# A change to a kernel

A Trainium2 kernel in raw Bass. Each change is traced through the code before it is run; then its result is given, and at the end why.

## The inputs

From the reference program:

~~~python
kernel_name = 'mk_adj_preln_d4_adj_r2_cf9ea5'
~~~

The reference program's inputs, by name, type and shape:

~~~text
x: float32 [8, 2048, 64]
adj: float32 [8, 2048, 2048]
L0_gnn_U: float32 [2048, 16]
L0_gnn_w_scale: float32 []
L1_gnn_W: float32 [64, 64]
L1_gnn_a: float32 [128, 1]
L2_gnn_W1: float32 [64, 64]
L2_gnn_b1: float32 [64]
L2_gnn_W2: float32 [64, 64]
L2_gnn_b2: float32 [64]
L2_gnn_W_ih: float32 [192, 64]
L2_gnn_b_ih: float32 [192]
L2_gnn_W_hh: float32 [192, 64]
L2_gnn_b_hh: float32 [192]
L3_gnn_gamma: float32 [64]
L3_gnn_beta: float32 [64]
L3_gnn_W: float32 [64, 64]
L3_gnn_b: float32 [64]
~~~

## The kernel

This version passes the check below. Parts that the changes do not touch are left out, as marked.

~~~python
from contextlib import ExitStack
import concourse.bass as bass
from concourse import mybir
ALU = mybir.AluOpType
ACT = mybir.ActivationFunctionType
AX = mybir.AxisListType.X
F32 = mybir.dt.float32
F16 = mybir.dt.float16
BF16 = mybir.dt.bfloat16
I32 = mybir.dt.int32
P = 128
CB = 4
MAT_SCALE = 1024.0
VEC_SCALE = 64.0
UNSCALE = 1.0 / (MAT_SCALE * VEC_SCALE)
ATT_SCALE = 1024.0
RING = 5
WARM = (68, 36, 10, 24)
FIN = 4
LEAD = 1
LATE = 3
STEEP = float(2 ** 40)
LN_EPS = 1e-5
BN_EPS = 1e-5
DEG_EPS = 1e-12
RSQRT_STEPS = 11
LN_STEPS = 6 + RSQRT_STEPS
U_SCALE = 16.0
W_SCALE = 256.0
class Chain:
    def __init__(self, eng, sem, base):
        self.eng, self.sem, self.base, self.n = eng, sem, base, 0
    def do(self, ins):
        ins.then_inc(self.sem, 1)
        self.n += 1
    def settle(self, back=0):
        self.eng.wait_ge(self.sem, self.base + (self.n - back))
    def link(self, ins):
        self.do(ins)
        self.settle()
def rsqrt(ch, eng, y, x, t):
    yi = y.bitcast(I32)
    ch.link(eng.tensor_scalar(t.bitcast(I32), x.bitcast(I32), 1, None, ALU.logical_shift_right))
    ch.link(eng.tensor_scalar(yi, t.bitcast(I32), -1.0, 1597463007.0, ALU.mult, ALU.add))
    for _ in range(3):
        ch.link(eng.scalar_tensor_tensor(out=t, in0=y, scalar=-0.5, in1=y, op0=ALU.mult, op1=ALU.mult))
        ch.link(eng.tensor_tensor(t, t, x, ALU.mult))
        ch.link(eng.scalar_tensor_tensor(out=y, in0=t, scalar=1.5, in1=y, op0=ALU.add, op1=ALU.mult))
def gnn_kernel(nc, x, adj, U, w_scale, L1W, L1a, W1, b1, W2, b2, W_ih, b_ih, W_hh, b_hh,
               gamma, beta, L3W, L3b, out, xs, vs):
    B, N, C = x.shape
    R = U.shape[1]
    NB = N // P
    NQ = NB // CB
    D = C + 1
    UK = 3 * R
    chunks = [(n, k) for n in range(NB) for k in range(n // CB + 1)]
    NCH = len(chunks)
    first_chunk = [chunks.index((n, 0)) for n in range(NB)]
    off_diag = [min(CB, n - CB * k) for n, k in chunks]
    up_index = [sum(1 for c in off_diag[:i] if c > 0) for i in range(NCH)]
    NUP = sum(1 for c in off_diag if c > 0)
    UPS = ((NUP + 1) // 2, NUP // 2)
    TCH = NB * NQ
# ... lines 65 to 69 left out
    with ctx:
        def sb(name, shape, dt):
            return ctx.enter_context(nc.sbuf_tensor(name, shape, dt))
        def sem(name):
            return ctx.enter_context(nc.semaphore(name))
        mat = sb("mat", [P, NB, NB, 2, P], F16)
        rows = sb("rows", [P, 2, N], F32)
        cols = sb("cols", [P, 2, NB, P], F32)
        s1row = cols[:, 0, :, :].rearrange("p i c -> p (i c)")
        m1T = s1row
        h_att = s1row[:, 0:NB * C].rearrange("p (i c) -> p i c", c=C)
        h_sq = s1row[:, NB * C:2 * NB * C].rearrange("p (i c) -> p i c", c=C)
        c16 = cols[:, 1, :, :].rearrange("p i c -> p (i c)").bitcast(F16)
        hs = c16[:, 0:NB * P].rearrange("p (i c) -> p i c", c=P)
        hT = c16[:, NB * P:2 * NB * P]
        u_nat = cols[:, 0, :, :].rearrange("p i c -> p (i c)").bitcast(F16)[:, 0:2 * NB * UK] \
            .rearrange("p (o i c) -> p o i c", o=2, i=NB)
        cat = sb("cat", [P, NB, 2 * C + 1], F32)
        h = cat[:, :, C:2 * C]
        h1 = cat[:, :, C:2 * C + 1]
        xt = sb("xt", [P, NB, C], F32)
        vec = sb("vec", [P, NB, 2 * D], F16)
        vec_d = sb("vec_d", [P, NB, 2 * D], F16)
        u_st = vec_d[:, :, :].rearrange("p i c -> p (i c)")[0:UK, 0:N]
        vout = vec_d[:, :, :].bitcast(F32)
        tmp = sb("tmp", [P, NB, D], F32)
        scr = sb("scr", [P, 6 * 512], F32)
        a_sum_b = scr[:, 0:1024].rearrange("p (s n) -> p s n", s=2)
        s_sig_b = scr[:, 1024:2048].rearrange("p (s n) -> p s n", s=2)
        k_f32_b = scr[:, 2048:3072].rearrange("p (s n) -> p s n", s=2)
        half = scr[:, :].bitcast(F16).rearrange("p (s n) -> p s n", n=512)
        pos_b, neg_b = half[:, 0:RING, :], half[:, RING:2 * RING, :]
        t_rz = scr[:, 0:512].rearrange("p (i c) -> p i c", i=CB)
        t_pre = scr[:, 512:768].rearrange("p (i c) -> p i c", i=CB)
        t_n = scr[:, 768:1024].rearrange("p (i c) -> p i c", i=CB)
        t_w = scr[:, 1024:1280].rearrange("p (i c) -> p i c", i=CB)
        msum = scr[:, 1280:1280 + CB * D].rearrange("p (i c) -> p i c", i=CB)
        catT = scr[:, 1600:1600 + CB * P]
        yred = sb("yred", [P, 2, 8 * D], F32)
        u_mv = yred[:, :, :].rearrange("p a c -> p (a c)").bitcast(F16)[0:UK, 0:N]
        nsum = yred[:, 0, :].rearrange("p (s c) -> p s c", c=D)
        nwt = yred[:, 1, :].rearrange("p (s c) -> p s c", c=D)
        yq = sb("yq", [P, CB, C], F32)
        rsum = sb("rsum", [P, NB, NQ], F32)
        st = sb("st", [P, 8, NB], F32)
        mean, var, deg, rstd, dinv, tn, dscale, sqd = (st[:, i, :] for i in range(8))
        var_deg, roots, root_tmp = (st[:, i:i + 2, :].rearrange("p t i -> p (t i)") for i in (1, 3, 5))
        coef = sb("coef", [P, 4, NB], F32)
        s2st = sb("s2st", [P, NB], F32)
        small = sb("small", [P, 4], F32)
        wsc = sb("wsc", [P, 1], F32)
        ident = sb("ident", [P, P], F32)
        ident16 = sb("ident16", [P, P], F16)
        zeros16 = sb("zeros16", [P, P], F16)
        ones16 = sb("ones16", [P, P], F16)
        onesf = sb("onesf", [P, P], F32)
        wa_hi = sb("wa_hi", [P, C + 2], F16)
# ... lines 127 to 143 left out
        e_last = yred[0:1, 0, 2 * C:2 * C + D]
        a12 = scr[0:C, 0:2]
        g_rz = scr[:, 128:256]
        g_n = scr[:, 256:384]
        bih = scr[0:C, 384:384 + 3 * C]
        bhh = scr[0:C, 576:576 + 3 * C]
        bsum = scr[0:C, 768:1024]
        bhi = scr[0:C, 1024:1152].bitcast(F16)
        blo = scr[0:C, 1152:1280].bitcast(F16)
        waT = scr[0:C, 1280:1280 + P]
        wa = scr[:, 1408:1408 + C + 2]
        wa_s = scr[:, 1480:1480 + C + 2]
        w1s = scr[:, 1552:1552 + C]
        fold = yred[0:C, 0, 0:D]
        fmat = mat[:, :, :, :, :].rearrange("p j i s c -> p (j i s c)").bitcast(F32)
        fin_v = [fmat[:, t * NB * D:(t + 1) * NB * D].rearrange("p (i c) -> p i c", c=D) for t in range(FIN)]
        fin_x = [fmat[:, FIN * NB * D + t * NB * C:FIN * NB * D + (t + 1) * NB * C]
                 .rearrange("p (i c) -> p i c", c=C) for t in range(FIN)]
        fin_vt = [scr[:, 0:512], scr[:, 512:1024]]
        fin_r = [scr[:, 1024:1280], scr[:, 1280:1536]]
        fin_y = [scr[:, 1536:1792], scr[:, 1792:2048]]
        t_elu = scr[:, 2816:2816 + CB * C].rearrange("p (i c) -> p i c", c=C)
        tp = ctx.enter_context(nc.psum_tensor("tp", [P, 2, 512], F32))
        acc = [ctx.enter_context(nc.psum_tensor(f"acc{i}", [P, 3, 512], F32)) for i in range(2)]
        def t_bank(c, wide):
            return (tp[:, 0, :], tp[:, 1, :], acc[0][:, 2, :], acc[1][:, 2, :])[c % (4 if wide else 2)]
# ... lines 170 to 192 left out
        kup_done = [sem(f"kup_done{i}") for i in range(2)]
        deg_done, deg_read, dh_done, v0_hi, v0_done, y_done, y_read, x1_done = (
            sem(n) for n in ("deg_done", "deg_read", "dh_done", "v0_hi", "v0_done", "y_done", "y_read", "x1_done"))
        ln0_step, h0_ready, deg_step, y_step, v_step, f_step = (
            sem(n) for n in ("ln0_step", "h0_ready", "deg_step", "y_step", "v_step", "f_step"))
        a2t_done, ahi_done, alo_done = (sem(n) for n in ("a2t_done", "ahi_done", "alo_done"))
        h_ready, ht_t, ht_cp, wh_mm, s1_mm, s1_cp, mx_in, mx_t, mx_r, mx_b = (sem(n) for n in (
            "h_ready", "ht_t", "ht_cp", "wh_mm", "s1_mm", "s1_cp", "mx_in", "mx_t", "mx_r", "mx_b"))
        nb_done, wh_read, hatt_ready, hs_hi, hs_lo, p_step = (sem(n) for n in (
            "nb_done", "wh_read", "hatt_ready", "hs_hi", "hs_lo", "p_step"))
        sq_done, v3_step = sem("sq_done"), sem("v3_step")
        coef_in, coef_done, bw_ready, bw_hi, b_ready, g1_done, g2_pool, g2_dve, pos_done, g_used = (sem(n) for n in (
            "coef_in", "coef_done", "bw_ready", "bw_hi", "b_ready", "g1_done", "g2_pool", "g2_dve", "pos_done", "g_used"))
        acc_done, acc_read, elu_in, elu_exp, m1_mm, m1_cp, m_mm, m_sum, v_hi, v_ready = (sem(n) for n in (
            "acc_done", "acc_read", "elu_in", "elu_exp", "m1_mm", "m1_cp", "m_mm", "m_sum", "v_hi", "v_ready"))
        msg_in, msg_done, cat_t, cat_cp, gate_mm, rz_done, pre_done, n_done, gru_done = (sem(n) for n in (
            "msg_in", "msg_done", "cat_t", "cat_cp", "gate_mm", "rz_done", "pre_done", "n_done", "gru_done"))
        x3_ready, m3_in, v3_done = sem("x3_ready"), sem("m3_in"), sem("v3_done")
        f_mm, f_vt, f_vtcp, f_out, f_relu, f_y, f_add = (sem(n) for n in (
            "f_mm", "f_vt", "f_vtcp", "f_out", "f_relu", "f_y", "f_add"))
        def known(b, k):
            return isinstance(b, int) and b * NCH + k <= 0
        def pool_g2(g):
            return g - g // 3
        POOL_G2 = pool_g2(TCH)
        PREP_AT = (8, 16, 24, 32, 38)
        HT_AT = 13
        block = ctx.enter_context(nc.Block())
        W_DMAS = 19
        SET_POOL, SET_IDENT, SET_WAT, SET_WA, SET_DVE = 10, 1, 16, 27, 29
        DEG_STEPS, V_STEPS = 3 + RSQRT_STEPS, 124
        F_SUMS, F_FOLD, F_ALL = 1, 21, 22
        @block.sync
        def _(sp):
            sp.dma_start(tmp[:, :, 0:R], U.rearrange("(i p) r -> p i r", p=P)).then_inc(w_in, 16)
            sp.dma_start(wsc[:, :], w_scale.partition_broadcast(P)).then_inc(w_in, 16)
            for o in (0, C):
                sp.dma_start(wa[o:o + C, 0:C], L1W).then_inc(w_in, 16)
                sp.dma_start(w1s[o:o + C, :], W1).then_inc(w_in, 16)
            for t in range(2):
                sp.dma_start(a12[:, t:t + 1], L1a[C * t:C * t + C, :]).then_inc(w_in, 16)
            sp.dma_start(w2s[:, :], W2).then_inc(w_in, 16)
            sp.dma_start(b1s[:, :], b1.rearrange("(c o) -> c o", o=1)).then_inc(w_in, 16)
            sp.dma_start(b2s[:, :], b2.partition_broadcast(P)).then_inc(w_in, 16)
            sp.dma_start(g_rz[:, 0:C], W_ih[0:2 * C, :]).then_inc(w_in, 16)
            sp.dma_start(g_rz[:, C:2 * C], W_hh[0:2 * C, :]).then_inc(w_in, 16)
            sp.wait_ge(set_pool, 1)
            sp.dma_start(g_n[0:C, 0:C], W_ih[2 * C:3 * C, :]).then_inc(w_in, 16)
            sp.dma_start(g_n[C:2 * C, C:2 * C], W_hh[2 * C:3 * C, :]).then_inc(w_in, 16)
            sp.dma_start(bih, b_ih.partition_broadcast(C)).then_inc(w_in, 16)
# ... lines 243 to 245 left out
            def load_step(b, n, first):
                s = n % 2
                if not (first and n < 2):
                    back = first_chunk[n - 1] if n >= 2 else first_chunk[NB - 1] - NCH if n == 0 else 0
                    sp.wait_ge(asum_done, b * NCH + back)
                sp.dma_start(rows[:, s, 0:(n + 1) * P], adj_rows[b, n, :, 0:(n + 1) * P]).then_inc(row_in[s], 16)
                if n > 0:
                    if first and n == 1:
                        sp.wait_ge(set_dve, SET_DVE)
                    sp.dma_start(cols[:, s, 0:n, :], adj_cols[b, :, 0:n, n * P:(n + 1) * P]).then_inc(col_in[s], 16)
            def load_residual(b):
                sp.dma_start(xt[:, :, :], xv[b]).then_inc(xr_in, 16)
            def store_x1(b):
                sp.wait_ge(x1_done, b * NQ + NQ)
                sp.dma_start(xs[b], xt[:, :, :]).then_inc(x1_out, 16)
                sp.wait_ge(x1_out, b * 16 + 16)
# ... lines 262 to 265 left out
            with sp.Fori(1, B) as b:
                for n in range(NB):
                    load_step(b, n, False)
                    if n == 1:
                        sp.wait_ge(v0_done, b)
                        sp.dma_start(h, xv[b]).then_inc(x0_in, 16)
                store_x1(b - 1)
                load_residual(b)
            def load_row(b, i, first):
                s = i % 2
                if first and i < 2:
                    sp.wait_ge(asum_done, B * NCH)
                else:
                    sp.wait_ge(a2t_done, b * TCH + NQ * (i - 1))
                sp.dma_start(rows[:, s, :], adj_rows[b, i]).then_inc(arow_in[s], 16)
            def store_x3(b):
                sp.wait_ge(gru_done, b * NQ + NQ)
                sp.dma_start(xs[b], xt[:, :, :]).then_inc(x3_out, 16)
            def store_v(b):
                sp.wait_ge(v3_done, b * NQ + NQ)
                sp.dma_start(vs[b], vout).then_inc(v3_out, 16)
# ... lines 287 to 306 left out
            def load_final(t, s):
                sp.dma_start(fin_v[s], vs[t * FIN + s]).then_inc(fin_in[s], 16)
                sp.dma_start(fin_x[s], xs[t * FIN + s]).then_inc(fin_in[s], 16)
            def store_final(t, s):
                sp.wait_ge(f_add, t * (FIN * NQ) + (s + 1) * NQ)
                sp.dma_start(outv[t * FIN + s], fin_x[s]).then_inc(fin_out[s], 16)
# ... lines 313 to 325 left out
        USES = NB // 2
        def row_landed(eng, b, n):
            eng.wait_ge(row_in[n % 2], b * (16 * USES) + 16 * (n // 2 + 1))
        def col_landed(eng, b, n):
            uses, use = (USES - 1, n // 2) if n % 2 == 0 else (USES, n // 2 + 1)
            eng.wait_ge(col_in[n % 2], b * (16 * uses) + 16 * use)
        @block.tensor
        def _(pe):
# ... lines 334 to 348 left out
            def k_step(b, n, late, beside=None):
                for k in range(n // CB + 1):
                    ck = first_chunk[n] + k
                    m0, m1 = CB * k, min(CB * k + CB, n + 1)
                    if k == 0:
                        row_landed(pe, b, n)
# ... lines 355 to 390 left out
            def finish_k(b, late):
                while late:
                    upper(b, late.pop(0))
                pe.matmul(deg_ps, zeros16[:, :], zeros16[:, 0:NB], start=False, stop=True,
                          skip_group_check=True).then_inc(deg_done, 1)
            def y_block(b, i, part=None):
                if part is not None and part > 0:
                    pass
                elif i == 0:
                    pe.wait_ge(v0_done, b + 1)
                    for o in range(2):
                        pe.wait_ge(kup_done[o], b * UPS[o] + UPS[o])
# ... lines 403 to 417 left out
                def products(ck):
                    for i in range(NB):
                        if ck == min(first_chunk[i] + LEAD - 1, NCH - 1):
                            y_block(b - 1, i)
# ... lines 422 to 440 left out
            def vec_part(a, o, i, js):
                for j in js:
                    pe.matmul(a[:, o:o + 2 * D], mat[:, j, i, 0, :], vec[:, j, :],
                              start=(j == 0), stop=False, skip_group_check=True)
                    ins = pe.matmul(a[:, o:o + D], mat[:, j, i, 1, :], vec[:, j, 0:D],
                                    start=False, stop=(j == NB - 1), skip_group_check=True)
                return ins
            def h_transposed(b, layer):
                use = b * 2 + (layer - 1)
                for half in range(2):
                    pe.wait_ge(hs_lo, use * 2 + (half + 1))
                    for i in range(8):
                        ins = pe.transpose(hT_ps[layer - 1][half][:, i * P:(i + 1) * P], hs[:, 8 * half + i, :], ident16[:, :])
                    ins.then_inc(ht_t, 1)
            def stay_warm(bank, n):
                for _ in range(n):
                    pe.matmul(bank, zeros16[:, :], hT[:, 0:512], start=True, stop=True)
            def split_product(dst, hT_part, w_hi, w_lo, h_stationary):
                for part, w, rows_ in ((0, w_hi, P), (1, w_lo, C)):
                    a, v = (hT_part, w) if h_stationary else (w, hT_part)
                    ins = pe.matmul(dst, a[0:rows_], v[0:rows_], start=(part == 0), stop=(part == 1))
                return ins
# ... lines 463 to 537 left out
            def cat_transposed(b, q):
                pe.wait_ge(msg_done, b * NQ + (q + 1))
                for i in range(CB):
                    ins = pe.transpose(tp[:, q % 2, i * P:(i + 1) * P], cat[:, CB * q + i, 0:2 * C], ident[:, :])
                ins.then_inc(cat_t, 1)
            def gates(b, q):
                pe.wait_ge(cat_cp, b * NQ + (q + 1))
                if q >= 1:
                    pe.wait_ge(pre_done, b * NQ + q)
                for i in range(CB):
                    g = gate_ps[i // 2][:, i % 2, :]
                    pe.matmul(g, catT[:, i * P:(i + 1) * P], wcat[:, :], start=True, stop=False)
                    ins = pe.matmul(g, ones16[0:C, :], bias2[:, :], start=False, stop=True)
                ins.then_inc(gate_mm, 1)
            def layer3(b, follow):
                pe.wait_ge(acc_read, b * (3 * NQ) + NQ + (NQ - 1))
                stay_warm(acc[0][:, 0, :], WARM[1])
                pe.wait_ge(v_ready, b * 4 + 4)
                def block_part(i, k):
                    q = i // CB
                    if q >= 2 and i % CB == 0 and k == 0:
                        pe.wait_ge(acc_read, b * (3 * NQ) + 2 * NQ + (q - 1))
                    ins = vec_part(acc[q % 2][:, (i % CB) // 2, :], (i % 2) * 2 * D, i, range(CB * k, CB * k + CB))
                    if i % CB == CB - 1 and k == NQ - 1:
                        ins.then_inc(acc_done, 1)
# ... lines 563 to 591 left out
            def final_transposed(t, c):
                s, q = c // NQ, c % NQ
                if q == 0:
                    pe.wait_ge(fin_in[s], t * 32 + 32)
                for i in range(CB):
                    ins = pe.transpose(tp[0:D, c % 2, i * P:(i + 1) * P], fin_v[s][:, CB * q + i, :], ident[:, :])
                ins.then_inc(f_vt, 1)
            stay_warm(acc[0][:, 0, :], WARM[3])
            with pe.Fori(0, B // FIN) as t:
                final_transposed(t, 0)
# ... lines 602 to 613 left out
        def _(act):
            def k_sig(b, ck):
                w = (min(CB, chunks[ck][0] + 1 - CB * chunks[ck][1])) * P
                act.wait_ge(slog_done, b * NCH + (ck + 1))
                if not known(b, ck - 1):
                    act.wait_ge(kf_done, b * NCH + (ck - 1))
                act.activation(s_sig_b[:, ck % 2, 0:w], s_ps[:, ck % 2, 0:w], ACT.Sigmoid,
                               scale=1.0 / (U_SCALE * U_SCALE)).then_inc(sig_done, 1)
            def k_hi(b, ck):
                n, k = chunks[ck]
                m0, m1 = CB * k, min(CB * k + CB, n + 1)
                act.wait_ge(kf_done, b * NCH + (ck + 1))
                if not isinstance(b, int):
                    act.wait_ge(y_done, (b - 1) * NB + (n + 1))
                act.activation(mat[:, n, m0:m1, 0, :],
                               k_f32_b[:, ck % 2, 0:(m1 - m0) * P].rearrange("p (i c) -> p i c", c=P),
                               ACT.Copy).then_inc(khi_done, 1)
            def k_up(b, ck):
                n, k = chunks[ck]
                off, u = off_diag[ck], up_index[ck]
                if off <= 0 or u % 2 == 1:
                    return
                act.wait_ge(kup_t, b * NUP + (u + 1))
                act.activation(mat[:, CB * k:CB * k + off, n, :, :],
                               k_ps[u % 2][:, 0:off * 2 * P].rearrange("p (m s c) -> p m s c", s=2, c=P),
                               ACT.Copy).then_inc(kup_done[0], 1)
            def k_batch(b):
                for ck in range(NCH + LATE + 1):
                    if ck < NCH:
                        k_sig(b, ck)
                    if ck >= LATE + 1:
                        k_up(b, ck - LATE - 1)
                    if 1 <= ck <= NCH:
                        k_hi(b, ck - 1)
                act.wait_ge(dh_done, b + 1)
                act.activation(vec[:, :, 0:C], tmp[:, :, 0:C], ACT.Copy, scale=VEC_SCALE).then_inc(v0_hi, 1)
            k_batch(0)
            with act.Fori(1, B) as b:
                k_batch(b)
            def a_hi(b, c, wide):
                i, k = c // NQ, c % NQ
                act.wait_ge(a2t_done, b * TCH + (c + 1))
                act.activation(mat[:, CB * k:CB * k + CB, i, 0, :],
                               t_bank(c, wide).rearrange("p (j c) -> p j c", c=P), ACT.Copy,
                               scale=MAT_SCALE).then_inc(ahi_done, 1)
            for c in range(TCH):
                a_hi(0, c, False)
            def h_parts(b, layer, half):
                src, ready = (h_att, hatt_ready) if layer == 1 else (h, h_ready)
                act.wait_ge(ready, b * 2 + (half + 1))
                s = slice(8 * half, 8 * half + 8)
                act.activation(hs[:, s, 0:C], src[:, s, :], ACT.Copy).then_inc(hs_hi, 1)
            def h_copy(b, layer):
                for half in range(2):
                    act.wait_ge(ht_t, (b * 2 + (layer - 1)) * 2 + (half + 1))
                    act.activation(hT[:, half * 8 * P:(half + 1) * 8 * P], hT_ps[layer - 1][half], ACT.Copy).then_inc(ht_cp, 1)
            def layer1(b):
                for c in range(NQ):
                    act.wait_ge(s1_mm, b * NQ + (c + 1))
                    act.activation(s1row[:, c * 512:(c + 1) * 512], s1_ps[c], ACT.Copy,
                                   scale=1.0 / W_SCALE).then_inc(s1_cp, 1)
                act.wait_ge(coef_in, b + 1)
                act.activation(coef[:, :, :], coef[:, :, :], ACT.Exp, scale=1.0 / W_SCALE).then_inc(coef_done, 1)
                for half in range(2):
                    for t in range(2):
                        act.wait_ge(bw_ready, b * 4 + (2 * half + t + 1))
                        if half == 0 and t == 1:
                            act.wait_ge(v3_out, b * 16 + 16)
                        act.activation((vec, vec_d)[t][:, 8 * half:8 * half + 8, 0:D], tmp[:, 8 * t:8 * t + 8, :],
                                       ACT.Copy).then_inc(bw_hi, 1)
                for g in range(TCH):
                    q, j = g // NB, g % NB
                    if g >= RING:
                        act.wait_ge(g_used, b * TCH + (g - RING + 1))
                    act.activation(pos_b[:, g % RING, :], s1row[:, q * 512:(q + 1) * 512], ACT.Sigmoid,
                                   bias=s2st[:, j:j + 1], scale=STEEP).then_inc(pos_done, 1)
                    if q >= 1 and j == 5:
                        elu(b, q - 1)
                elu(b, NQ - 1)
            def elu(b, q):
                act.wait_ge(elu_in, b * NQ + (q + 1))
                act.activation(t_elu, t_elu, ACT.Exp).then_inc(elu_exp, 1)
            def layer2(b):
                for half in range(2):
                    h_parts(b, 2, half)
                h_copy(b, 2)
                for c in range(NQ):
                    act.wait_ge(m1_mm, b * NQ + (c + 1))
                    src = acc[0][0:C, c, :] if c < 2 else acc[1][0:C, 0, :] if c == 2 else tp[0:C, 0, :]
                    act.activation(m1T[0:C, c * 512:(c + 1) * 512], src, ACT.Relu, bias=b1s[:, 0:1],
                                   scale=1.0 / W_SCALE).then_inc(m1_cp, 1)
                for half in range(2):
                    s = slice(8 * half, 8 * half + 8)
                    act.wait_ge(m_sum, b * 2 + (half + 1))
                    act.activation(vec[:, s, 0:C], tmp[:, s, 0:C], ACT.Relu, scale=VEC_SCALE).then_inc(v_hi, 1)
                def gate_copies(q):
                    act.wait_ge(cat_t, b * NQ + (q + 1))
                    if q >= 1:
                        act.wait_ge(gate_mm, b * NQ + q)
                    act.activation(catT, tp[:, q % 2, :], ACT.Copy).then_inc(cat_cp, 1)
                    act.wait_ge(gate_mm, b * NQ + (q + 1))
                    if q >= 1:
                        act.wait_ge(gru_done, b * NQ + q)
                    for i in range(2):
                        ins = act.activation(t_rz[:, 2 * i:2 * i + 2, :], gate_ps[i][:, :, 0:2 * C], ACT.Tanh, scale=0.5)
                    ins.then_inc(rz_done, 1)
                def n_gate(q):
                    act.wait_ge(pre_done, b * NQ + (q + 1))
                    act.activation(t_n, t_pre, ACT.Tanh).then_inc(n_done, 1)
                for q in range(NQ):
                    if q >= 1:
                        gate_copies(q - 1)
                    act.wait_ge(msg_in, b * NQ + (q + 1))
                    act.activation(cat[:, CB * q:CB * q + CB, 0:C], msum[:, :, 0:C], ACT.Relu,
                                   scale=UNSCALE).then_inc(msg_done, 1)
                    if q >= 1:
                        n_gate(q - 1)
                gate_copies(NQ - 1)
                n_gate(NQ - 1)
            def layer3(b, follow):
                for half in range(2):
                    s = slice(8 * half, 8 * half + 8)
                    act.wait_ge(m3_in, b * 2 + (half + 1))
                    act.activation(vec[:, s, 0:D], tmp[:, s, :], ACT.Copy, scale=VEC_SCALE).then_inc(v_hi, 1)
                if follow:
                    for c in range(TCH):
                        a_hi(b + 1, c, True)
                        if c == PREP_AT[3] + 3:
                            for half in range(2):
                                h_parts(b + 1, 1, half)
# ... lines 744 to 755 left out
            def final_copy(t, c):
                act.wait_ge(f_vt, t * (FIN * NQ) + (c + 1))
                act.activation(fin_vt[c % 2][0:D, :], tp[0:D, c % 2, :], ACT.Copy).then_inc(f_vtcp, 1)
            with act.Fori(0, B // FIN) as t:
                final_copy(t, 0)
                for c in range(FIN * NQ):
# ... lines 762 to 764 left out
                    if c >= 2:
                        act.wait_ge(f_y, t * (FIN * NQ) + (c - 1))
                    act.activation(fin_r[c % 2], acc[c % 2][:, 0, 0:CB * C], ACT.Relu, scale=0.99).then_inc(f_relu, 1)
        @block.gpsimd
        def _(pool):
# ... lines 770 to 782 left out
            with pool.Fori(0, B) as b:
                for ck, (n, k) in enumerate(chunks):
                    m0, m1 = CB * k, min(CB * k + CB, n + 1)
                    pool.wait_ge(khi_done, b * NCH + (ck + 1))
                    pool.tensor_tensor(mat[:, n, m0:m1, 1, :],
                                       k_f32_b[:, ck % 2, 0:(m1 - m0) * P].rearrange("p (i c) -> p i c", c=P),
                                       mat[:, n, m0:m1, 0, :], ALU.subtract).then_inc(klo_done, 1)
            with pool.Fori(0, B) as b:
                for g in range(TCH):
                    if g % 3 < 2:
                        pool.wait_ge(g1_done, b * TCH + (g + 1))
                        pool.tensor_tensor(neg_b[:, g % RING, :], neg_b[:, g % RING, :], pos_b[:, g % RING, :],
                                           ALU.subtract).then_inc(g2_pool, 1)
                pool.wait_ge(x3_ready, b * 2 + 2)
                pool.tensor_tensor(h_sq, h, h, ALU.mult).then_inc(sq_done, 1)
                for q in range(NQ):
                    pool.wait_ge(acc_read, b * (3 * NQ) + 2 * NQ + (q + 1))
                    pool.tensor_tensor(msum, msum, sqd[:, CB * q:CB * q + CB].unsqueeze(2).to_broadcast([P, CB, D]),
                                       ALU.mult).then_inc(v3_step, 1)
                    pool.wait_ge(v3_step, b * NQ + (q + 1))
# ... lines 803 to 808 left out
        def _(dve):
            def centred(ch, src, dst, blocks):
                s = slice(*blocks)
                wide = [P, blocks[1] - blocks[0], C]
                src, sq, xc = src[:, s, :], dst[:, s, :], tmp[:, s, 0:C]
                mean, var = st[:, 0, s], st[:, 1, s]
                ch.link(dve.tensor_reduce(mean, src, AX, ALU.add))
                ch.link(dve.tensor_scalar(mean, mean, -1.0 / C, None, ALU.mult))
                ch.link(dve.tensor_tensor(xc, src, mean.unsqueeze(2).to_broadcast(wide), ALU.add))
                ch.link(dve.tensor_tensor(sq, xc, xc, ALU.mult))
                ch.link(dve.tensor_reduce(var, sq, AX, ALU.add))
                ch.link(dve.tensor_scalar(var, var, 1.0 / C, LN_EPS, ALU.mult, ALU.add))
            def scaled(dst, ready, blocks):
                s = slice(*blocks)
                wide = [P, blocks[1] - blocks[0], C]
                dve.scalar_tensor_tensor(out=dst[:, s, :], in0=tmp[:, s, 0:C], scalar=0.0,
                                         in1=rstd[:, s].unsqueeze(2).to_broadcast(wide),
                                         op0=ALU.max, op1=ALU.mult).then_inc(ready, 1)
            def layer_norm(ch, src, dst, ready, blocks=(0, NB)):
                s = slice(*blocks)
                centred(ch, src, dst, blocks)
                rsqrt(ch, dve, rstd[:, s], var[:, s], tn[:, s])
                scaled(dst, ready, blocks)
            dve.wait_ge(set_pool, SET_POOL)
            dve.wait_ge(w_in, 16 * W_DMAS)
            ch = Chain(dve, set_dve, 0)
            u16 = tmp[:, :, R:2 * R]
            ch.link(dve.tensor_copy(ident16[:, :], ident[:, :]))
            assert ch.n == SET_IDENT
            ch.link(dve.tensor_scalar(u16, tmp[:, :, 0:R], U_SCALE, None, ALU.mult))
            ch.link(dve.tensor_copy(u_nat[:, 0, :, 0:R], u16))
            ch.link(dve.tensor_tensor(u_nat[:, 0, :, 2 * R:3 * R], u16, u_nat[:, 0, :, 0:R], ALU.subtract))
            ch.do(dve.tensor_copy(u_nat[:, 0, :, R:2 * R], u_nat[:, 0, :, 0:R]))
            ch.do(dve.tensor_copy(u_nat[:, 1, :, 0:R], u_nat[:, 0, :, 0:R]))
# ... lines 843 to 847 left out
            ch.link(dve.tensor_copy(bhi, bsum))
            ch.link(dve.tensor_tensor(blo, bsum, bhi, ALU.subtract))
            ch.do(dve.tensor_copy(bias2[0:1, :], bhi[0:1, :]))
            ch.do(dve.tensor_copy(bias2[32:33, :], blo[32:33, :]))
# ... lines 852 to 859 left out
            ch.link(dve.tensor_copy(wa_hi[:, :], wa_s))
            ch.do(dve.tensor_tensor(wa_lo[:, :], wa_s, wa_hi[:, :], ALU.subtract))
            ch.link(dve.tensor_scalar(w1s, w1s, W_SCALE, None, ALU.mult))
            ch.link(dve.tensor_copy(w1_hi[:, :], w1s))
            ch.do(dve.tensor_tensor(w1_lo[:, :], w1s, w1_hi[:, :], ALU.subtract))
            ch.do(dve.tensor_copy(wa1_hi[:, :], wa_hi[:, C:C + 1].to_broadcast([P, P])))
            ch.link(dve.tensor_copy(wa1_lo[:, :], wa_lo[:, C:C + 1].to_broadcast([P, P])))
            assert ch.n == SET_WA, ch.n
            dve.wait_ge(set_pe, 3)
# ... lines 869 to 873 left out
            def k_sum(b, ck):
                n, k = chunks[ck]
                w = min(CB, n + 1 - CB * k) * P
                if k == 0:
                    row_landed(dve, b, n)
                dve.wait_ge(at_done, b * NCH + (ck + 1))
                if not known(b, ck - 1):
                    dve.wait_ge(kf_done, b * NCH + (ck - 1))
                dve.tensor_tensor(a_sum_b[:, ck % 2, 0:w], rows[:, n % 2, CB * k * P:CB * k * P + w],
                                  tp[:, ck % 2, 0:w], ALU.add).then_inc(asum_done, 1)
            def k_mul(b, ck):
                n, k = chunks[ck]
                w = min(CB, n + 1 - CB * k) * P
                dve.wait_ge(sig_done, b * NCH + (ck + 1))
                dve.wait_ge(asum_done, b * NCH + (ck + 1))
                if not known(b, ck - 1):
                    dve.wait_ge(klo_done, b * NCH + (ck - 1))
                dve.scalar_tensor_tensor(out=k_f32_b[:, ck % 2, 0:w], in0=a_sum_b[:, ck % 2, 0:w],
                                         scalar=0.5 * MAT_SCALE, in1=s_sig_b[:, ck % 2, 0:w], op0=ALU.mult,
                                         op1=ALU.mult, accum_out=rsum[:, n, k:k + 1]).then_inc(kf_done, 1)
            def k_up(b, ck):
                n, k = chunks[ck]
                off, u = off_diag[ck], up_index[ck]
                if off <= 0 or u % 2 == 0:
                    return
                dve.wait_ge(kup_t, b * NUP + (u + 1))
                dve.tensor_copy(mat[:, CB * k:CB * k + off, n, :, :],
                                k_ps[u % 2][:, 0:off * 2 * P].rearrange("p (m s c) -> p m s c", s=2, c=P)) \
                    .then_inc(kup_done[1], 1)
            def y_post(b, q):
# ... lines 904 to 909 left out
                dve.tensor_tensor(yq[:, :, :], yq[:, :, :],
                                  dscale[:, CB * q:CB * q + CB].unsqueeze(2).to_broadcast([P, CB, C]),
                                  ALU.mult).then_inc(y_step, 1)
                dve.wait_ge(y_step, b * NQ + (q + 1))
# ... lines 914 to 916 left out
            def k_batch(b, last):
                ln = Chain(dve, ln0_step, b * (6 + LN_STEPS))
                for ck in range(NCH + LATE + 1):
                    n = chunks[ck][0] if ck < NCH else NB
                    if last is not None and n % CB == 0 and n > 0 and (ck == NCH or n < NB and chunks[ck][1] == 0):
                        y_post(last, n // CB - 1)
                    if ck < NCH:
                        k_sum(b, ck)
                    if 1 <= ck <= NCH:
                        k_mul(b, ck - 1)
                    if ck >= LATE + 1:
                        k_up(b, ck - LATE - 1)
                    if ck < NCH and chunks[ck][1] == 0:
                        if n == 9:
                            dve.wait_ge(x0_in, b * 16 + 16)
                            centred(ln, h, h, (0, 8))
                        if n == 10:
                            centred(ln, h, h, (8, NB))
                        if n == 11:
                            rsqrt(ln, dve, rstd, var, tn)
                        if n == 12:
                            scaled(h, h0_ready, (0, 8))
                            scaled(h, h0_ready, (8, NB))
                assert ln.n == 6 + LN_STEPS, ln.n
                ch = Chain(dve, deg_step, b * DEG_STEPS)
                dve.wait_ge(kf_done, b * NCH + NCH)
                ch.link(dve.tensor_reduce(deg, rsum[:, :, :], AX, ALU.add))
                dve.wait_ge(deg_done, b + 1)
                dve.tensor_tensor(deg, deg, deg_ps, ALU.add).then_inc(deg_read, 1)
                dve.wait_ge(deg_read, b + 1)
                dve.wait_ge(h0_ready, b * 2 + 2)
                ch.link(dve.tensor_scalar(deg, deg, 1.0 / MAT_SCALE, DEG_EPS, ALU.mult, ALU.max))
                rsqrt(ch, dve, dinv, deg, tn)
                ch.do(dve.tensor_scalar(dscale, dinv, wsc[:, 0:1], UNSCALE, ALU.mult, ALU.mult))
                dve.tensor_tensor(tmp[:, :, 0:C], h, dinv.unsqueeze(2).to_broadcast([P, NB, C]),
                                  ALU.mult).then_inc(dh_done, 1)
                dve.wait_ge(v0_hi, b + 1)
                dve.scalar_tensor_tensor(out=vec[:, :, C:2 * C], in0=tmp[:, :, 0:C], scalar=VEC_SCALE,
                                         in1=vec[:, :, 0:C], op0=ALU.mult, op1=ALU.subtract).then_inc(v0_done, 1)
                assert ch.n == DEG_STEPS, ch.n
            k_batch(0, None)
            with dve.Fori(1, B) as b:
                k_batch(b, b - 1)
            def a_lo(b, c, wide):
                i, k = c // NQ, c % NQ
                dve.wait_ge(ahi_done, b * TCH + (c + 1))
                dve.scalar_tensor_tensor(out=mat[:, CB * k:CB * k + CB, i, 1, :],
                                         in0=t_bank(c, wide).rearrange("p (j c) -> p j c", c=P), scalar=MAT_SCALE,
                                         in1=mat[:, CB * k:CB * k + CB, i, 0, :], op0=ALU.mult,
                                         op1=ALU.subtract).then_inc(alo_done, 1)
            for c in range(TCH):
                if c % (NQ * CB) == NQ * (CB - 1):
                    y_post(B - 1, c // (NQ * CB))
                a_lo(0, c, False)
            def wide(v, q=None):
                if q is None:
                    return v.unsqueeze(2).to_broadcast([P, NB, C])
                return v[:, CB * q:CB * q + CB].unsqueeze(2).to_broadcast([P, CB, C])
            def low_part(b, layer, half):
                src = h_att if layer == 1 else h
                s = slice(8 * half, 8 * half + 8)
                dve.wait_ge(hs_hi, (b * 2 + (layer - 1)) * 2 + (half + 1))
                dve.tensor_tensor(hs[:, s, C:2 * C], src[:, s, :], hs[:, s, 0:C], ALU.subtract).then_inc(hs_lo, 1)
            def prepare(b, part, ch):
                if part == 0:
# ... lines 982 to 993 left out
            def layer1(b, ch):
# ... lines 995 to 1003 left out
                ch.link(dve.scalar_tensor_tensor(out=tn, in0=var, scalar=0.2, in1=var, op0=ALU.mult, op1=ALU.max))
                ch.do(dve.tensor_tensor(coef[:, 0, :], var, tn, ALU.subtract))
                ch.do(dve.scalar_tensor_tensor(out=coef[:, 1, :], in0=var, scalar=0.2, in1=tn, op0=ALU.mult,
                                               op1=ALU.subtract))
                ch.do(dve.tensor_scalar(coef[:, 2, :], s2, top, None, ALU.subtract))
                ch.do(dve.tensor_scalar(s2st[:, :], s2, STEEP / W_SCALE, None, ALU.mult))
                ch.settle(1)
# ... lines 1011 to 1013 left out
                for half in range(2):
                    s = slice(8 * half, 8 * half + 8)
                    for t in range(2):
                        w, part = coef[:, 2 + t, s], tmp[:, 8 * t:8 * t + 8, :]
                        if half == 1:
                            dve.wait_ge(b_ready, b * 2 + 1)
                        ins = dve.tensor_tensor(part[:, :, 0:C], wh_ps[:, s, :],
                                                w.unsqueeze(2).to_broadcast([P, 8, C]), ALU.mult)
                        if half == 1 and t == 1:
                            ins.then_inc(wh_read, 1)
                        dve.tensor_scalar(part[:, :, C:D], w.unsqueeze(2), W_SCALE, None, ALU.mult).then_inc(bw_ready, 1)
                    for t in range(2):
                        v = (vec, vec_d)[t]
                        dve.wait_ge(bw_hi, b * 4 + (2 * half + t + 1))
                        ins = dve.tensor_tensor(v[:, s, D:2 * D], tmp[:, 8 * t:8 * t + 8, :], v[:, s, 0:D], ALU.subtract)
                    ins.then_inc(b_ready, 1)
                dve.wait_ge(s1_cp, b * NQ + NQ)
                def neighbours(g):
                    q, j = g // NB, g % NB
                    if g >= RING:
                        dve.wait_ge(g_used, b * TCH + (g - RING + 1))
                    dve.tensor_scalar(neg_b[:, g % RING, :].rearrange("p (i c) -> p i c", c=P),
                                      mat[:, j, CB * q:CB * q + CB, 0, :], 0.0, None, ALU.is_gt).then_inc(nb_done, 1)
                def positive(g):
                    dve.wait_ge(nb_done, b * TCH + (g + 1))
                    dve.wait_ge(pos_done, b * TCH + (g + 1))
                    dve.tensor_tensor(pos_b[:, g % RING, :], neg_b[:, g % RING, :], pos_b[:, g % RING, :],
                                      ALU.mult).then_inc(g1_done, 1)
                def negative(g):
                    if g % 3 == 2:
                        dve.wait_ge(g1_done, b * TCH + (g + 1))
                        dve.tensor_tensor(neg_b[:, g % RING, :], neg_b[:, g % RING, :], pos_b[:, g % RING, :],
                                          ALU.subtract).then_inc(g2_dve, 1)
                def post(q):
                    a = acc[q % 2]
                    dve.wait_ge(acc_done, b * (3 * NQ) + (q + 1))
                    for bank in range(3):
                        k = min(3, 2 * CB - 3 * bank)
                        ins = dve.tensor_reduce(nsum[:, 3 * bank:3 * bank + k, :],
                                                a[:, bank, 0:k * 2 * D].rearrange("p (i s c) -> p i c s", s=2, c=D),
                                                AX, ALU.add)
                    ins.then_inc(acc_read, 1)
                    dve.wait_ge(acc_read, b * (3 * NQ) + (q + 1))
                    for t in range(2):
                        ch.do(dve.tensor_tensor(nwt[:, CB * t:CB * t + CB, :], nsum[:, CB * t:CB * t + CB, :],
                                                coef[:, t, CB * q:CB * q + CB].unsqueeze(2).to_broadcast([P, CB, D]),
                                                ALU.mult))
                    ch.settle()
                    ch.link(dve.tensor_tensor(nsum[:, 0:CB, :], nwt[:, 0:CB, :], nwt[:, CB:2 * CB, :], ALU.add))
                    den = tn[:, 0:CB]
                    ch.link(dve.reciprocal(den.unsqueeze(2), nsum[:, 0:CB, C:D]))
                    ch.link(dve.tensor_tensor(yq[:, :, :], nsum[:, 0:CB, 0:C],
                                              den.unsqueeze(2).to_broadcast([P, CB, C]), ALU.mult))
                    dve.tensor_scalar(t_elu, yq[:, :, :], 0.0, None, ALU.min).then_inc(elu_in, 1)
                    return q
                def post_end(q):
                    dve.wait_ge(elu_exp, b * NQ + (q + 1))
                    ch.link(dve.scalar_tensor_tensor(out=yq[:, :, :], in0=yq[:, :, :], scalar=0.0, in1=t_elu,
                                                     op0=ALU.max, op1=ALU.add))
                    x_q = xt[:, CB * q:CB * q + CB, :]
                    ch.link(dve.scalar_tensor_tensor(out=x_q, in0=yq[:, :, :], scalar=-1.0, in1=x_q,
                                                     op0=ALU.add, op1=ALU.add))
# ... lines 1076 to 1089 left out
            def values(b, ch, half):
                s = slice(8 * half, 8 * half + 8)
                ch.do(dve.tensor_tensor(tmp[:, s, 0:C], h[:, s, :], dinv[:, s].unsqueeze(2).to_broadcast([P, 8, C]),
                                        ALU.mult))
                dve.tensor_copy(tmp[:, s, C:D], dinv[:, s].unsqueeze(2)).then_inc(m3_in, 1)
            def layer2(b, ch):
                centred(ch, xt, h, (8, NB))
# ... lines 1097 to 1099 left out
                for half in range(2):
                    low_part(b, 2, half)
                ch.do(dve.memset(vec[:, :, C:D], VEC_SCALE))
                ch.do(dve.memset(vec[:, :, 2 * D - 1:2 * D], 0.0))
                for half in range(2):
                    s = slice(8 * half, 8 * half + 8)
                    dve.wait_ge(m_mm, b * 2 + (half + 1))
                    dve.tensor_tensor(tmp[:, s, 0:C], m_ps[:, s, :], b2s[:, :].unsqueeze(1).to_broadcast([P, 8, C]),
                                      ALU.add).then_inc(m_sum, 1)
                for half in range(2):
                    s = slice(8 * half, 8 * half + 8)
                    dve.wait_ge(v_hi, b * 4 + (half + 1))
                    ch.link(dve.tensor_scalar(tmp[:, s, 0:C], tmp[:, s, 0:C], 0.0, VEC_SCALE, ALU.max, ALU.mult))
                    dve.tensor_tensor(vec[:, s, D:D + C], tmp[:, s, 0:C], vec[:, s, 0:C],
                                      ALU.subtract).then_inc(v_ready, 1)
                def message(q):
                    dve.wait_ge(acc_done, b * (3 * NQ) + NQ + (q + 1))
                    if q >= 1:
                        dve.wait_ge(msg_done, b * NQ + q)
                    for k in range(2):
                        ins = dve.tensor_reduce(msum[:, 2 * k:2 * k + 2, :],
                                                acc[q % 2][:, k, 0:4 * D].rearrange("p (i s c) -> p i c s", s=2, c=D),
                                                AX, ALU.add)
                    ins.then_inc(acc_read, 1)
                    dve.wait_ge(acc_read, b * (3 * NQ) + NQ + (q + 1))
                    dve.tensor_scalar(deg[:, CB * q:CB * q + CB].unsqueeze(2), msum[:, :, C:D], UNSCALE, None,
                                      ALU.mult).then_inc(msg_in, 1)
                def gru(q):
                    dve.wait_ge(rz_done, b * NQ + (q + 1))
                    for k in range(2):
                        s = slice(2 * k, 2 * k + 2)
                        ch.do(dve.scalar_tensor_tensor(out=t_w[:, s, :], in0=t_rz[:, s, 0:C], scalar=1.0,
                                                       in1=gate_ps[k][:, :, 3 * C:4 * C], op0=ALU.add, op1=ALU.mult))
                    ch.settle()
                    for k in range(2):
                        s = slice(2 * k, 2 * k + 2)
                        ins = dve.scalar_tensor_tensor(out=t_pre[:, s, :], in0=t_w[:, s, :], scalar=0.5,
                                                       in1=gate_ps[k][:, :, 2 * C:3 * C], op0=ALU.mult, op1=ALU.add)
                    ins.then_inc(pre_done, 1)
                def gru_end(q):
                    hq, xq = h[:, CB * q:CB * q + CB, :], xt[:, CB * q:CB * q + CB, :]
                    dve.wait_ge(n_done, b * NQ + (q + 1))
                    ch.link(dve.tensor_tensor(t_w, hq, t_n, ALU.subtract))
                    ch.link(dve.scalar_tensor_tensor(out=t_w, in0=t_rz[:, :, C:2 * C], scalar=1.0, in1=t_w,
                                                     op0=ALU.add, op1=ALU.mult))
                    ch.link(dve.scalar_tensor_tensor(out=t_w, in0=t_w, scalar=0.5, in1=t_n, op0=ALU.mult, op1=ALU.add))
                    dve.tensor_tensor(xq, xq, t_w, ALU.add).then_inc(gru_done, 1)
# ... lines 1147 to 1162 left out
            def layer3(b, ch, follow):
                def values_low(half):
                    s = slice(8 * half, 8 * half + 8)
                    dve.wait_ge(v_hi, b * 4 + 2 + (half + 1))
                    dve.scalar_tensor_tensor(out=vec[:, s, D:2 * D], in0=tmp[:, s, :], scalar=VEC_SCALE,
                                             in1=vec[:, s, 0:D], op0=ALU.mult, op1=ALU.subtract).then_inc(v_ready, 1)
                layer_norm(ch, xt, h, x3_ready, (8, NB))
                dve.wait_ge(x3_ready, b * 2 + 2)
                values(b, ch, 1)
                values_low(0)
                ch.link(dve.tensor_tensor(sqd, deg, dinv, ALU.mult))
                ch.link(dve.tensor_scalar(sqd, sqd, -UNSCALE, None, ALU.mult))
                values_low(1)
# ... lines 1176 to 1180 left out
                def post(q):
                    dve.wait_ge(acc_done, b * (3 * NQ) + 2 * NQ + (q + 1))
                    if q >= 1:
                        dve.wait_ge(v3_done, b * NQ + q)
                    for k in range(2):
                        ins = dve.tensor_reduce(msum[:, 2 * k:2 * k + 2, :],
                                                acc[q % 2][:, k, 0:4 * D].rearrange("p (i s c) -> p i c s", s=2, c=D),
                                                AX, ALU.add)
                    ins.then_inc(acc_read, 1)
# ... lines 1190 to 1200 left out
            def layers(b, follow):
                ch = Chain(dve, v_step, b * V_STEPS)
                layer1(b, ch)
                layer2(b, ch)
                layer3(b, ch, follow)
                assert ch.n == V_STEPS, ch.n
# ... lines 1207 to 1243 left out
_INS = ['x', 'adj', 'L0_gnn_U', 'L0_gnn_w_scale', 'L1_gnn_W', 'L1_gnn_a', 'L2_gnn_W1', 'L2_gnn_b1', 'L2_gnn_W2',
        'L2_gnn_b2', 'L2_gnn_W_ih', 'L2_gnn_b_ih', 'L2_gnn_W_hh', 'L2_gnn_b_hh', 'L3_gnn_gamma', 'L3_gnn_beta',
        'L3_gnn_W', 'L3_gnn_b']
def kernel(**inputs):
# ... lines 1248 to 1253 left out
    for name in _INS:
        a = _np.ascontiguousarray(inputs[name])
        arrays[f"in_{name}_dram"] = a
        args.append(nc.dram_tensor(f"in_{name}_dram", a.shape, _mybir.dt.from_np(a.dtype), kind="ExternalInput").ap())
    b, n, c = inputs["x"].shape
    out = nc.dram_tensor("out_0_dram", (b, n, c), _mybir.dt.float32, kind="ExternalOutput").ap()
    xs = nc.dram_tensor("x_scratch", (b, P, n // P, c), _mybir.dt.float32, kind="Internal").ap()
    vs = nc.dram_tensor("v_scratch", (b, P, n // P, c + 1), _mybir.dt.float32, kind="Internal").ap()
# ... lines 1262 to 1265 left out
~~~

## The check

Each version is built for the chip and then run in the instruction-level simulator with its race detector on. The run must end, and the outputs must be finite and agree with the reference within bounds. A version can fail by a data race, a semaphore race, a deadlock, NaN or inf, wrong values, a read of memory that it has not written, or a refusal by the build. The simulator fills memory that was never written with NaN and refuses most reads of bytes that still belong to an earlier tile.

## Change 1, to the kernel above

~~~diff
--- before.py
+++ after.py
@@ -15,7 +15,7 @@
 UNSCALE = 1.0 / (MAT_SCALE * VEC_SCALE)
 ATT_SCALE = 1024.0
 RING = 5
-WARM = (68, 36, 10, 24)
+WARM = (68, 48, 10, 12)
 FIN = 4
 LEAD = 1
 LATE = 3
@@ -215,7 +215,7 @@
         def pool_g2(g):
             return g - g // 3
         POOL_G2 = pool_g2(TCH)
-        PREP_AT = (8, 16, 24, 32, 38)
+        PREP_AT = (6, 12, 20, 28, 34)
         HT_AT = 13
         block = ctx.enter_context(nc.Block())
         W_DMAS = 19
@@ -645,8 +645,10 @@
                         k_up(b, ck - LATE - 1)
                     if 1 <= ck <= NCH:
                         k_hi(b, ck - 1)
-                act.wait_ge(dh_done, b + 1)
-                act.activation(vec[:, :, 0:C], tmp[:, :, 0:C], ACT.Copy, scale=VEC_SCALE).then_inc(v0_hi, 1)
+                for half in range(2):
+                    s = slice(8 * half, 8 * half + 8)
+                    act.wait_ge(dh_done, b * 2 + (half + 1))
+                    act.activation(vec[:, s, 0:C], tmp[:, s, 0:C], ACT.Copy, scale=VEC_SCALE).then_inc(v0_hi, 1)
             k_batch(0)
             with act.Fori(1, B) as b:
                 k_batch(b)
@@ -685,7 +687,7 @@
                     q, j = g // NB, g % NB
                     if g >= RING:
                         act.wait_ge(g_used, b * TCH + (g - RING + 1))
-                    act.activation(pos_b[:, g % RING, :], s1row[:, q * 512:(q + 1) * 512], ACT.Sigmoid,
+                    act.activation(pos_b[:, g % RING, :], s1row[:, q * 512:(q + 1) * 512], ACT.Relu,
                                    bias=s2st[:, j:j + 1], scale=STEEP).then_inc(pos_done, 1)
                     if q >= 1 and j == 5:
                         elu(b, q - 1)
@@ -948,11 +950,15 @@
                 ch.link(dve.tensor_scalar(deg, deg, 1.0 / MAT_SCALE, DEG_EPS, ALU.mult, ALU.max))
                 rsqrt(ch, dve, dinv, deg, tn)
                 ch.do(dve.tensor_scalar(dscale, dinv, wsc[:, 0:1], UNSCALE, ALU.mult, ALU.mult))
-                dve.tensor_tensor(tmp[:, :, 0:C], h, dinv.unsqueeze(2).to_broadcast([P, NB, C]),
-                                  ALU.mult).then_inc(dh_done, 1)
-                dve.wait_ge(v0_hi, b + 1)
-                dve.scalar_tensor_tensor(out=vec[:, :, C:2 * C], in0=tmp[:, :, 0:C], scalar=VEC_SCALE,
-                                         in1=vec[:, :, 0:C], op0=ALU.mult, op1=ALU.subtract).then_inc(v0_done, 1)
+                for s in (slice(0, 8), slice(8, NB)):
+                    dve.tensor_tensor(tmp[:, s, 0:C], h[:, s, :], dinv[:, s].unsqueeze(2).to_broadcast([P, 8, C]),
+                                      ALU.mult).then_inc(dh_done, 1)
+                for half in range(2):
+                    s = slice(8 * half, 8 * half + 8)
+                    dve.wait_ge(v0_hi, b * 2 + (half + 1))
+                    ins = dve.scalar_tensor_tensor(out=vec[:, s, C:2 * C], in0=tmp[:, s, 0:C], scalar=VEC_SCALE,
+                                                   in1=vec[:, s, 0:C], op0=ALU.mult, op1=ALU.subtract)
+                ins.then_inc(v0_done, 1)
                 assert ch.n == DEG_STEPS, ch.n
             k_batch(0, None)
             with dve.Fori(1, B) as b:
@@ -1038,7 +1044,7 @@
                     dve.wait_ge(nb_done, b * TCH + (g + 1))
                     dve.wait_ge(pos_done, b * TCH + (g + 1))
                     dve.tensor_tensor(pos_b[:, g % RING, :], neg_b[:, g % RING, :], pos_b[:, g % RING, :],
-                                      ALU.mult).then_inc(g1_done, 1)
+                                      ALU.min).then_inc(g1_done, 1)
                 def negative(g):
                     if g % 3 == 2:
                         dve.wait_ge(g1_done, b * TCH + (g + 1))
~~~

### Trace

1. Hunks in order.
   - WARM[1] goes from 36 to 48 and WARM[3] from 24 to 12. These are counts of `stay_warm` matmuls into `acc[0][:, 0, :]`.
   - PREP_AT changes from (8, 16, 24, 32, 38) to (6, 12, 20, 28, 34). Printed use: `c == PREP_AT[3] + 3` on ScalarE.
   - ScalarE `k_batch`: the vec copy is split into two halves, waiting on `dh_done` at 2b+1 and 2b+2 and incrementing `v0_hi` twice.
   - ScalarE `layer1`: Sigmoid becomes Relu, into `pos_b`.
   - VectorE `k_batch`: the tmp product and the low part are split in halves. They touch `tmp`, `vec`, `dh_done`, `v0_hi` and `v0_done`.
   - VectorE `positive`: `ALU.mult` becomes `ALU.min`, on `pos_b` and `neg_b`.

2. WARM. The call is `stay_warm(acc[0][:, 0, :], WARM[1])`, after `pe.wait_ge(acc_read, b * (3 * NQ) + NQ + (NQ - 1))`. With NQ=4, the value at b=0 is 7, so message(2), the last layer-2 reader of `acc[0][:, 0, :]`, has incremented. Message(3) reads acc[1]. Each warm matmul has `start=True, stop=True` with zero weights, so 48 leave what 36 left, and the following `vec_part` begins each slice with its own start. The last use, with WARM[3], comes before the final loop, and 12 repeats leave the same zeros as 24. Nothing waits on a count of these matmuls.

3. PREP_AT. TCH = 16·4 = 64. ScalarE now enters `h_parts(b + 1, 1, half)` after a_hi of c=31 instead of c=35. It waits for `hatt_ready`, which the partly omitted `prepare` raises. The question is whether ScalarE can block VectorE before part 3 at 28. A VectorE `a_lo` at c=28 needs `ahi_done` 29, already issued by ScalarE before c=31. Part 4 at 34 stays three chunks beyond 31, as 38 stood beyond 35. If VectorE at part 4 waits for `hs_hi`, ScalarE has reached it from c=31. The exact placement of the parts, and the SP order behind the loads that `prepare` needs, are left out and remain undecided.

4. Split of the vec copy, semaphores.
   - VectorE increments `dh_done` twice per batch. b=0: 1, 2. b=1: 3, 4. Last: 2B-1, 2B.
   - ScalarE waits `b * 2 + (half + 1)`: 1 and 2, then 3 and 4, ending at 2B-1 and 2B.
   - `v0_hi` likewise reaches 2b+1 and 2b+2, and VectorE waits for exactly those.
   - `v0_done` is raised once per batch by the final `ins.then_inc(v0_done, 1)`, so `pe.wait_ge(v0_done, b + 1)` and `sp.wait_ge(v0_done, b)` keep their arithmetic.
   - No cycle: both VectorE products are issued before its first `v0_hi` wait.

5. Split of the vec copy, data.
   - Half 0 of `tmp` covers blocks 0 to 7 and half 1 covers 8 to 15, with NB=16. The broadcast `[P, 8, C]` matches both.
   - ScalarE reads half 0 only after `dh_done` 2b+1, whose producer is that half.
   - VectorE then reads `tmp` and the high part after `v0_hi`, which follows that chain.
   - `dinv` is written by linked `rsqrt` steps, so its last write is settled before the products. The dscale `ch.do` does not write `dinv`.
   - The first low-part instruction has no increment of its own. The question is whether `v0_done` covers it. The Trainium skill's PSUM page states that the VectorE queue is strict FIFO, and an increment attached to an engine instruction fires on completion. The second low-part write follows the first on that queue, so `v0_done` from the second covers both.
   - Could ScalarE overwrite `vec` half 0 while TensorE still reads the previous batch? Its `k_hi` already waited `y_done` up to (b-1)·NB+NB, so that reading is complete.
   - `tmp` is next rewritten by the next batch's `centred`, after VectorE has waited for both `v0_hi` counts. This place is clean.

6. Name scope. `half` outside is the fp16 view of `scr`. Inside both `k_batch` functions `half` becomes a local loop index, and no printed line there uses the view. `s` is local too. `C_BATCH` assertions depend only on `ch.n`; the new lines use no `ch.do`, so DEG_STEPS is unchanged. (Correction: the printed assertion is `assert ch.n == DEG_STEPS`.)

7. Relu and min, as algebra. ScalarE forms STEEP·s1 + s2st, with s1row unscaled by W_SCALE and `s2st` equal to s2·STEEP/W_SCALE. Its sign is the sign of s1+s2.
   - Formerly Sigmoid gave almost exactly 0 or 1.
   - Now Relu gives 0 or a large positive number, and `min(neg_b, pos_b)` with neg_b in {0, 1} gives 0 or 1, and 0 for a non-neighbour.
   - With s1+s2 below 2^-40 the result could be fractional, which is negligible.
   - `negative` then subtracts a value in {0, 1}.
   The final indicator is right in value.

8. Relu, as storage. `pos_b` comes from `half = scr[:, :].bitcast(F16)`, so the output is fp16, whose largest finite value is 65504. STEEP is `float(2 ** 40)`, about 1.1e12, and the diff does not alter it. The affine result for an edge score of 0.1 is 1.1e11, finite in fp32. Only a score below about 6e-8 stays within 65504. Thus for g=0, slot 0, nearly every positive element is written as fp16 overflow. At g=5, slot 0 is reused with the same magnitude, and g=63 in slot 3 is no different. Does any line clamp before the store? The instruction is one activation with scale and bias; the clamp is the later VectorE min, after the store to SBUF.

9. Consequence of step 8. The page on ScalarE gives FP32 internal compute. The Trainium skill does not say whether the fp16 conversion saturates. With an ordinary IEEE conversion the bytes hold +inf. `min(1, inf)` is 1 and `min(0, inf)` is 0, so no NaN arises and the outputs could be finite. But +inf is present in an SBUF tile on the way, in the first batch, on every schedule. Formerly Sigmoid kept this tile within [0, 1].

10. Remaining legality. `ALU.min` takes the same fp16 SBUF operands as `ALU.mult` did, on the same engine, and Relu is already used here with bias and scale. Ring reuse through `g_used`, `nb_done` and `pos_done` is unchanged.

11. Weighing. The split copy closes by counts and queue order, and WARM is harmless. PREP_AT rests partly on unseen lines but keeps its spacing. The fault met first and on every schedule is the fp16 overflow of the Relu at scale 2^40. The forecast is infinity on the way, with doubt about whether the check objects to an infinity that the next min removes.

Verdict before the run: it produces NaN or inf (chance of passing: 44 in 100).

### Result

The version produced NaN or inf.

~~~text
NonfiniteError: scr has 48647 nonfinite elements, 74.22943115234375%
~~~

## Trying a fix

Steps 8 and 9 found this fault: the Relu at scale `STEEP` overflows the fp16 `pos_b`, a view of `scr`. 48647 elements at 74.229% make 65536, one 128 by 512 slot. The repair must store that result in a wider-ranged 2-byte type and keep Relu and min.

~~~diff
--- before.py
+++ after.py
@@ -100,4 +100,5 @@
         half = scr[:, :].bitcast(F16).rearrange("p (s n) -> p s n", n=512)
         pos_b, neg_b = half[:, 0:RING, :], half[:, RING:2 * RING, :]
+        pos_range = scr[:, :].bitcast(BF16).rearrange("p (s n) -> p s n", n=512)[:, 0:RING, :]
         t_rz = scr[:, 0:512].rearrange("p (i c) -> p i c", i=CB)
         t_pre = scr[:, 512:768].rearrange("p (i c) -> p i c", i=CB)
@@ -688,5 +689,5 @@
                     if g >= RING:
                         act.wait_ge(g_used, b * TCH + (g - RING + 1))
-                    act.activation(pos_b[:, g % RING, :], s1row[:, q * 512:(q + 1) * 512], ACT.Relu,
+                    act.activation(pos_range[:, g % RING, :], s1row[:, q * 512:(q + 1) * 512], ACT.Relu,
                                    bias=s2st[:, j:j + 1], scale=STEEP).then_inc(pos_done, 1)
                     if q >= 1 and j == 5:
@@ -1044,5 +1045,5 @@
                     dve.wait_ge(nb_done, b * TCH + (g + 1))
                     dve.wait_ge(pos_done, b * TCH + (g + 1))
-                    dve.tensor_tensor(pos_b[:, g % RING, :], neg_b[:, g % RING, :], pos_b[:, g % RING, :],
+                    dve.tensor_tensor(pos_b[:, g % RING, :], neg_b[:, g % RING, :], pos_range[:, g % RING, :],
                                       ALU.min).then_inc(g1_done, 1)
                 def negative(g):
~~~

Scores times 2^40 lie far inside the bf16 range. VectorE reads the slot as bf16 and writes it back as fp16, so the bytes, ring waits and later readers of `pos_b` stay the same. Rounding cannot matter once min caps the value at 1. The risks are an unprinted reader of the slot before `g1_done`, mixed 2-byte types in one instruction, and the moved `PREP_AT`, whose users are partly left out. These are modest. Chance of passing: 85 in 100.

The patched version passed the check.

The run confirms that the overflow is gone, and it passes with the moved `PREP_AT` and the split copy, though no run tested those hunks alone; the patched version was not run on a chip. The patch cures the fault, keeps Relu, min and `STEEP`, and adds no wait. It gives up only mantissa bits of a value that the min caps. Other places in the printed lines cost more: a return to Sigmoid would also bound the stored value but would take back the change, and a smaller `STEEP` would widen the band of scores that give a fractional result. The remark on `PREP_AT` and early readers rested on left-out lines.

## Why change 1 failed

For this check the Relu's result has to be finite in the dtype in which it is stored and then read by the min, although the min would cap it: the fp16 view `half` sets that limit at 65504, and the min in `positive` comes after the store. Before the change Sigmoid bounded the value by 1, so the size of `STEEP` did not have to respect the fp16 limit.

On a chip the min would bring infinity back to 1 if the conversion gives infinity, so the outputs could be right; harm there is unclear (not run).

The trace in hindsight. The forecast was right. Step 8 decided it and holds.

Step 6 is false where it says "`C_BATCH` assertions"; the printed code has `assert ch.n == DEG_STEPS`, as the step itself corrected. Step 11 is false where it says that `PREP_AT` "keeps its spacing": the gap between the first two entries fell from 8 to 6, and only the later gaps stayed the same.

Step 9 rested on a guess about the fp16 conversion. The message settles for the simulator that a nonfinite value is stored, and settles the doubt in step 11 whether the check objects to an infinity that the next min would remove. Step 3 rested on the left-out lines of `prepare`; the patched version passed with the same `PREP_AT`, which settles that for the check.

To carry over. When a bounded activation such as Sigmoid is replaced by an unbounded one under a steep scale, work out scale times input plus bias for the largest input expected and compare it with the largest finite value of the output tile's dtype, even if the next instruction clamps it.
